# First raw-engine version of a residual depthwise causal convolution followed by a residual 256-step GRU, hand-synchronised over five engines

A Trainium2 kernel in raw Bass, reviewed for correctness before it was run.

## The reference

~~~python
import numpy as np
import jax
import jax.numpy as jnp
def _softmax(x, axis=-1):
    return jax.nn.softmax(x, axis=axis)
def _gelu(x):
    return jax.nn.gelu(x, approximate=True)
def _silu(x):
    return jax.nn.silu(x)
def _sigmoid(x):
    return jax.nn.sigmoid(x)
def _layernorm(x, axis=-1, eps=1e-05):
    m = jnp.mean(x, axis=axis, keepdims=True)
    v = jnp.var(x, axis=axis, keepdims=True)
    return (x - m) / jnp.sqrt(v + eps)
def _scatter_add(tgt, idx, src, axis=0):
    return tgt.at[idx].add(src)
def _segment_sum(src, seg, n):
    return jax.ops.segment_sum(src, seg, n)
kernel_name = 'mk_cond_resid_d2_seqx_r4_ea204d'
def setup_inputs(seed: int=0):
    np.random.seed(seed)
    _w = jnp.asarray
    def _rec_inputs():
        import jax
        import jax.numpy as jnp
        _rk = jax.random.key(seed)
        x = -0.000125 + 0.9999 * jax.random.normal(jax.random.fold_in(_rk, 1), (16, 256, 512), jnp.float32)
        _lenS = 256 - jax.random.randint(jax.random.fold_in(_rk, 7), (16,), 0, max(1, 256 // 4) + 1, jnp.int32)
        _lenS2 = 256 - jax.random.randint(jax.random.fold_in(_rk, 8), (16,), 0, max(1, 256 // 4) + 1, jnp.int32)
        cond_2048 = 0.000782532 + 0.100527 * jax.random.normal(jax.random.fold_in(_rk, 11), (16, 512), jnp.float32)
        return (x, cond_2048)
    x, cond_2048 = _rec_inputs()
    def _L0_cond_setup():
        import jax, jax.numpy as jnp
        import numpy as np
        key = jax.random.key(seed)
        k1, k2 = jax.random.split(key)
        B, T, C, K = (4, 1024, 512, 4)
        x = jax.random.normal(k1, (B, T, C), dtype=jnp.float32)
        w = jax.random.normal(k2, (K, 1, C), dtype=jnp.float32) * 0.1
        return {'x': x, 'w': w}
    _L0_cond_all = _L0_cond_setup()
    _L0_cond_in = {k: v for k, v in _L0_cond_all.items() if k in ()}
    del _L0_cond_all
    def _L1_cond_setup():
        import jax, jax.numpy as jnp
        import numpy as np
        B, T, D = (16, 128, 512)
        key = jax.random.key(seed)
        k0, k1, k2, k3 = jax.random.split(key, 4)
        scale = 1.0 / np.sqrt(D)
        return {'initial_state': jax.random.normal(k0, (B, D), jnp.float32), 'inputs': jax.random.normal(k1, (B, T, D), jnp.float32), 'W_ih': jax.random.normal(k2, (D, 3 * D), jnp.float32) * scale, 'W_hh': jax.random.normal(k3, (D, 3 * D), jnp.float32) * scale, 'b_ih': jnp.zeros((3 * D,), jnp.float32), 'b_hh': jnp.zeros((3 * D,), jnp.float32)}
    _L1_cond_all = _L1_cond_setup()
    _L1_cond_in = {k: v for k, v in _L1_cond_all.items() if k in ('W_ih', 'W_hh', 'b_ih', 'b_hh')}
    del _L1_cond_all
    return {'x': x, 'cond_2048': cond_2048, 'L1_cond_W_ih': _L1_cond_in['W_ih'], 'L1_cond_W_hh': _L1_cond_in['W_hh'], 'L1_cond_b_ih': _L1_cond_in['b_ih'], 'L1_cond_b_hh': _L1_cond_in['b_hh']}
def reference(x, cond_2048, L1_cond_W_ih, L1_cond_W_hh, L1_cond_b_ih, L1_cond_b_hh):
    import jax
    import jax.numpy as jnp
    def _L0_cond_ref(x, w):
        import jax, jax.numpy as jnp
        import numpy as np
        K = w.shape[0]
        C = x.shape[-1]
        y = jax.lax.conv_general_dilated(x, w, window_strides=(1,), padding=[(K - 1, 0)], dimension_numbers=('NHC', 'HIO', 'NHC'), feature_group_count=C)
        return y
    def _L1_cond_ref(initial_state, inputs, W_ih, W_hh, b_ih, b_hh):
        import jax, jax.numpy as jnp
        import numpy as np
        B, T, D = (16, 128, 512)
        def cell(h, x):
            gi = x @ W_ih + b_ih
            gh = h @ W_hh + b_hh
            i_r, i_z, i_n = jnp.split(gi, 3, axis=-1)
            h_r, h_z, h_n = jnp.split(gh, 3, axis=-1)
            r = jax.nn.sigmoid(i_r + h_r)
            z = jax.nn.sigmoid(i_z + h_z)
            n = jnp.tanh(i_n + r * h_n)
            h_new = (1.0 - z) * n + z * h
            return (h_new, h_new)
        xs = jnp.swapaxes(inputs, 0, 1)
        _, hs = jax.lax.scan(cell, initial_state, xs)
        return jnp.swapaxes(hs, 0, 1)
    x = x + _L0_cond_ref(x, cond_2048[:, None, :])
    x = x + _L1_cond_ref(cond_2048, x, L1_cond_W_ih, L1_cond_W_hh, L1_cond_b_ih, L1_cond_b_hh)
    return x
_drawn_inputs = setup_inputs
def setup_inputs(seed=0):
    import zlib
    import numpy as np
    out = dict(_drawn_inputs(seed))
    spreads = {'L1_cond_b_ih': (0.0, 0.1), 'L1_cond_b_hh': (0.0, 0.1)}
    factors = {}
    for name, (base, spread) in spreads.items():
        noise = np.random.default_rng([zlib.crc32(name.encode()), seed]).standard_normal(out[name].shape)
        drawn = base * np.exp(spread * noise) if base else spread * noise
        out[name] = jnp.asarray(drawn.astype(out[name].dtype))
    for name, factor in factors.items():
        out[name] = (out[name] * factor).astype(out[name].dtype)
    return out
~~~

## The kernel

A first version; none has passed the check yet.

The kernel keeps the 512 features as 128 partitions by 4 chunks. It computes x plus its 16-tap causal convolution on VectorE, two blocks of time steps ahead of the recurrence. TensorE and ScalarE prepare the input projections one block ahead. Each GRU step multiplies h by W_hh into four 32-partition strips of one PSUM bank, brings the result back with 32x32 vector transposes, and forms n's argument and the new h with interleaved two-element scans. GpSimd adds h into a four-slot ring of x1, and the sync engine stores each finished block while later blocks run.

~~~python
import concourse.bass as bass
from concourse import mybir
from contextlib import ExitStack
F32 = mybir.dt.float32
ALU = mybir.AluOpType
ACT = mybir.ActivationFunctionType
P = 128
J, C, D = 4, 4, 32
B, T, F = 16, 256, 512
K = 16
R, Z, N = 0, 1, 2
CB = C * B
BLOCKS = [4, 4, 8] + [16] * 15
STARTS = [sum(BLOCKS[:k]) for k in range(len(BLOCKS))]
NB = len(BLOCKS)
TB = max(BLOCKS)
RING = 4
def build(nc, x, cond, w_ih, w_hh, b_ih, b_hh, out):
    assert sum(BLOCKS) == T and J * D == P
    ctx = ExitStack()
    with ctx:
        def sb(name, shape):
            return ctx.enter_context(nc.sbuf_tensor(name, shape, F32))
        def pb(name):
            return ctx.enter_context(nc.psum_tensor(name, [P, 512], F32))
        def sem(name):
            return ctx.enter_context(nc.semaphore(name))
        xs = sb("xs", [P, C, (K - 1 + T) * B])
        x1 = sb("x1", [P, RING, C, TB * B])
        wih = sb("wih", [P, C, 3 * C, P])
        whh = sb("whh", [P, C, 3 * F])
        cnd = sb("cnd", [P, C, B])
        bih = sb("bih", [P, 3 * C])
        bhh = sb("bhh", [P, 3 * C])
        bsum = sb("bsum", [P, 3 * C])
        bhn = sb("bhn", [P, C, B])
        girz = sb("girz", [P, 2, 2, C, TB * B])
        gin = sb("gin", [P, 2, C, TB * B, 2])
        rp = sb("rp", [P, CB, 2])
        an = sb("an", [P, CB, 2])
        zcp = sb("zcp", [P, CB, 2])
        nzh = sb("nzh", [P, CB, 2])
        hp = sb("hp", [P, 2, CB, 2])
        gt = sb("gt", [P, 3, P])
        ur = sb("ur", [P, CB])
        uz = sb("uz", [P, CB])
        zz = sb("zz", [P, CB])
        pg = pb("pg")
        pgi = [pb(f"pgi{i}") for i in range(2)]
        s_wih, s_whh, s_small, s_xl = sem("s_wih"), sem("s_whh"), sem("s_small"), [sem(f"s_xl{i}") for i in range(2)]
        s_out = sem("s_out")
        s_init = sem("s_init")
        s_bias = sem("s_bias")
        s_cv = sem("s_cv")
        s_gi = sem("s_gi")
        s_ev = sem("s_ev")
        s_gh = sem("s_gh")
        s_tr = sem("s_tr")
        s_ur = sem("s_ur")
        s_hn = sem("s_hn")
        s_uz = sem("s_uz")
        s_r = sem("s_r")
        s_zc = sem("s_zc")
        s_z = sem("s_z")
        s_zh = sem("s_zh")
        s_an = sem("s_an")
        s_n = sem("s_n")
        s_h = sem("s_h")
        s_o = sem("s_o")
        block = ctx.enter_context(nc.Block())
        def h_of(t):
            return hp[:, (t + 1) % 2, :, 1]
        step_of = [(k, t - STARTS[k]) for k in range(NB) for t in range(STARTS[k], STARTS[k] + BLOCKS[k])]
        NCV = C * K
        NU = 3 * C
        def share(total, n, i):
            return range(total * i // n, total * (i + 1) // n)
        @block.sync
        def _(sp):
            sp.dma_start(cnd[:, :, :], cond).then_inc(s_small, 16)
            sp.dma_start(bih[:, :], b_ih).then_inc(s_small, 16)
            sp.dma_start(bhh[:, :], b_hh).then_inc(s_small, 16)
            for k in range(NB):
                a, n = STARTS[k], BLOCKS[k]
                if k >= 2:
                    sp.wait_ge(s_xl[k % 2], 16 * (k // 2))
                sp.dma_start(xs[:, :, (K - 1 + a) * B:(K - 1 + a + n) * B],
                             x[:, :, a * B:(a + n) * B]).then_inc(s_xl[k % 2], 16)
            for k in range(NB):
                a, n = STARTS[k], BLOCKS[k]
                sp.wait_ge(s_o, a + n)
                sp.dma_start(out[:, :, a * B:(a + n) * B], x1[:, k % RING, :, 0:n * B]).then_inc(s_out, 16)
            sp.wait_ge(s_out, 16 * NB)
        @block.gpsimd
        def _(pool):
            pool.memset(xs[:, :, 0:(K - 1) * B], 0.0).then_inc(s_init, 1)
            pool.memset(rp[:, :, :], 0.0).then_inc(s_init, 1)
            pool.memset(zcp[:, :, :], 0.0).then_inc(s_init, 1)
            for t in range(T):
                k, i = step_of[t]
                pool.wait_ge(s_z, t + 1)
                if t:
                    pool.wait_ge(s_h, t + 1)
                pool.tensor_tensor(nzh[:, :, 1], zz[:, :], h_of(t - 1), ALU.mult).then_inc(s_zh, 1)
                pool.wait_ge(s_h, t + 2)
                o = x1[:, k % RING, :, i * B:(i + 1) * B]
                pool.tensor_tensor(o, o, h_of(t).rearrange("p (c b) -> p c b", c=C), ALU.add).then_inc(s_o, 1)
        @block.tensor
        def _(pe):
            def product(k, q):
                n = BLOCKS[k] * B
                u, c = divmod(q, C)
                v = NU * k + u
                if c == 0 and v >= 2:
                    pe.wait_ge(s_ev, v - 1)
                if q == 0:
                    pe.wait_ge(s_cv, NCV * (k + 1))
                m = pe.matmul(pgi[v % 2][:, 0:n], wih[:, c, u, :], x1[:, k % RING, c, 0:n],
                              start=c == 0, stop=c == C - 1)
                if c == C - 1:
                    m.then_inc(s_gi, 1)
            pe.wait_ge(s_wih, 16)
            for q in range(NU * C):
                product(0, q)
            pe.wait_ge(s_whh, 16)
            pe.wait_ge(s_bias, 9)
            for t in range(T):
                pe.wait_ge(s_h, t + 1)
                for c in range(C):
                    for j in range(J):
                        m = pe.matmul(pg[D * j:D * j + B, 0:3 * P].rearrange("p (g n) -> p g n", g=3),
                                      hp[:, t % 2, B * c:B * (c + 1), 1],
                                      whh[:, c, :].rearrange("p (g j n) -> p j g n", g=3, j=J)[:, j],
                                      start=c == 0, stop=c == C - 1)
                m.then_inc(s_gh, 1)
                k, i = step_of[t]
                if k + 1 < NB:
                    for q in share(NU * C, BLOCKS[k], i):
                        product(k + 1, q)
        @block.scalar
        def _(act):
            act.dma_start(wih[:, :, :, :], w_ih).then_inc(s_wih, 16)
            act.dma_start(whh[:, :, :], w_hh).then_inc(s_whh, 16)
            act.wait_ge(s_bias, 9)
            def copy(k, u):
                n = BLOCKS[k] * B
                v = NU * k + u
                g, c = divmod(u, C)
                act.wait_ge(s_gi, v + 1)
                o = gin[:, k % 2, c, 0:n, 1] if g == N else girz[:, k % 2, g, c, 0:n]
                act.activation(o, pgi[v % 2][:, 0:n], ACT.Identity, bias=bsum[:, u:u + 1]).then_inc(s_ev, 1)
            for u in range(NU):
                copy(0, u)
            for t in range(T):
                k, i = step_of[t]
                act.wait_ge(s_ur, t + 1)
                act.activation(rp[:, :, 1], ur[:, :], ACT.Sigmoid).then_inc(s_r, 1)
                act.wait_ge(s_uz, t + 1)
                act.activation(zz[:, :], uz[:, :], ACT.Sigmoid).then_inc(s_z, 1)
                act.activation(zcp[:, :, 1], uz[:, :], ACT.Sigmoid, scale=-1.0).then_inc(s_zc, 1)
                act.wait_ge(s_an, t + 1)
                act.activation(nzh[:, :, 0], an[:, :, 1], ACT.Tanh).then_inc(s_n, 1)
                if k + 1 < NB:
                    n = BLOCKS[k]
                    for u in range(NU):
                        if (u + 1) * C - 1 in share(NU * C, n, i):
                            copy(k + 1, u)
        @block.vector
        def _(dve):
            trs = [0]
            def conv(k, q):
                a, n = STARTS[k], BLOCKS[k]
                tap, c = divmod(q, C)
                if q == 0:
                    dve.wait_ge(s_xl[k % 2], 16 * (k // 2 + 1))
                    if k >= RING:
                        dve.wait_ge(s_out, 16 * (k - RING + 1))
                if tap:
                    dve.wait_ge(s_cv, NCV * k + q - C + 1)
                o = x1[:, k % RING, c, 0:n * B]
                add = o if tap else xs[:, c, (K - 1 + a) * B:(K - 1 + a + n) * B]
                dve.scalar_tensor_tensor(o, xs[:, c, (a + tap) * B:(a + tap + n) * B], cnd[:, c, tap:tap + 1],
                                         add, ALU.mult, ALU.add).then_inc(s_cv, 1)
            def transpose(g):
                dve.transpose(gt[:, g, :], pg[:, g * P:(g + 1) * P]).then_inc(s_tr, 1)
                trs[0] += 1
                return trs[0]
            def product(g):
                return gt[:, g, :].rearrange("p (c r) -> p c r", c=C)[:, :, 0:B]
            dve.wait_ge(s_small, 48)
            dve.memset(pg[:, :], 0.0).then_inc(s_bias, 1)
            dve.tensor_tensor(bsum[:, 0:2 * C], bih[:, 0:2 * C], bhh[:, 0:2 * C], ALU.add).then_inc(s_bias, 1)
            dve.tensor_copy(bsum[:, 2 * C:], bih[:, 2 * C:]).then_inc(s_bias, 1)
            dve.memset(bhn[:, :, :], 0.0).then_inc(s_bias, 1)
            dve.wait_ge(s_bias, 4)
            for c in range(C):
                dve.tensor_scalar(bhn[:, c, :], bhn[:, c, :], bhh[:, 2 * C + c:2 * C + c + 1], None,
                                  ALU.add).then_inc(s_bias, 1)
            dve.tensor_copy(zz[:, :], zz[:, :]) if 0 else dve.memset(an[:, :, :], 0.0).then_inc(s_bias, 1)
            dve.wait_ge(s_init, 3)
            dve.tensor_copy(h_of(-1), cnd[:, :, :].rearrange("p c b -> p (c b)")).then_inc(s_h, 1)
            for k in range(2):
                for q in range(NCV):
                    conv(k, q)
            for t in range(T):
                k, i = step_of[t]
                todo = list(share(NCV, BLOCKS[k], i)) if k + 2 < NB else []
                early = todo[:(3 * len(todo) + 3) // 4]
                for q in early:
                    conv(k + 2, q)
                at = slice(i * B, (i + 1) * B)
                dve.wait_ge(s_gh, t + 1)
                nr = transpose(R)
                nn = transpose(N)
                nz = transpose(Z)
                if i == 0:
                    dve.wait_ge(s_ev, NU * (k + 1))
                dve.wait_ge(s_tr, nr)
                dve.tensor_tensor(ur[:, :].rearrange("p (c b) -> p c b", c=C), product(R),
                                  girz[:, k % 2, R, :, at], ALU.add).then_inc(s_ur, 1)
                dve.wait_ge(s_tr, nn)
                dve.tensor_tensor(gin[:, k % 2, :, at, 0], product(N), bhn[:, :, :], ALU.add).then_inc(s_hn, 1)
                dve.wait_ge(s_tr, nz)
                dve.tensor_tensor(uz[:, :].rearrange("p (c b) -> p c b", c=C), product(Z),
                                  girz[:, k % 2, Z, :, at], ALU.add).then_inc(s_uz, 1)
                dve.wait_ge(s_r, t + 1)
                dve.wait_ge(s_hn, t + 1)
                for c in range(C):
                    s = slice(c * B, (c + 1) * B)
                    m = dve.tensor_tensor_scan(an[:, s, :].rearrange("p n s -> p (n s)"),
                                               rp[:, s, :].rearrange("p n s -> p (n s)"),
                                               gin[:, k % 2, c, at, :].rearrange("p n s -> p (n s)"),
                                               0.0, ALU.mult, ALU.add)
                m.then_inc(s_an, 1)
                for q in todo[len(early):]:
                    conv(k + 2, q)
                dve.wait_ge(s_n, t + 1)
                dve.wait_ge(s_zc, t + 1)
                dve.wait_ge(s_zh, t + 1)
                if t:
                    dve.wait_ge(s_o, t)
                dve.tensor_tensor_scan(hp[:, (t + 1) % 2, :, :].rearrange("p n s -> p (n s)"),
                                       zcp[:, :, :].rearrange("p n s -> p (n s)"),
                                       nzh[:, :, :].rearrange("p n s -> p (n s)"),
                                       0.0, ALU.mult, ALU.add).then_inc(s_h, 1)
def kernel(x, cond_2048, L1_cond_W_ih, L1_cond_W_hh, L1_cond_b_ih, L1_cond_b_hh):
    import numpy as np
    import concourse.bacc as bacc
    from concourse.bass_utils import run_bass_kernel_spmd
    def rows(a):
        return np.ascontiguousarray(np.asarray(a).reshape(J, C, D, -1).transpose(0, 2, 1, 3).reshape(P, C, -1))
    def bias(b):
        return np.ascontiguousarray(np.asarray(b).reshape(3, J, C, D).transpose(1, 3, 0, 2).reshape(P, 3 * C))
    w_ih = rows(L1_cond_W_ih).reshape(P, C, 3, J, C, D).transpose(0, 1, 2, 4, 3, 5).reshape(P, C, 3 * C, P)
    arrays = {
        "x": rows(np.asarray(x).transpose(2, 1, 0).reshape(F, T * B)),
        "cond": rows(np.asarray(cond_2048).T),
        "w_ih": np.ascontiguousarray(w_ih),
        "w_hh": rows(L1_cond_W_hh),
        "b_ih": bias(L1_cond_b_ih),
        "b_hh": bias(L1_cond_b_hh),
    }
    nc = bacc.Bacc("TRN2", target_bir_lowering=False, num_devices=1)
    args = [nc.dram_tensor(n, a.shape, F32, kind="ExternalInput").ap() for n, a in arrays.items()]
    out = nc.dram_tensor("out", (P, C, T * B), F32, kind="ExternalOutput").ap()
    build(nc, *args, out)
    r = run_bass_kernel_spmd(nc, [arrays], core_ids=[0])
    got = r.results[0]["out"].reshape(J, D, C, T, B).transpose(4, 3, 0, 2, 1)
    return np.ascontiguousarray(got.reshape(B, T, F))
~~~

## The check

The check is the build for the chip, then a run in the instruction-level simulator with its race detector on. The run must end, and the outputs must be finite and agree with the reference within bounds. The ways it can end:

A. it passes
B. a data race: two accesses to the same memory (SBUF, PSUM or DRAM) that nothing orders, a PSUM bank conflict among them
C. a semaphore race: a wait that different increments can meet, or an increment or clear that is not ordered with a wait and can change what the wait sees
D. deadlock or hang: instructions wait on each other for ever, whether the build finds the cycle, the simulator stops, or the run times out
E. NaN or inf turns up in an output or on the way
F. wrong values: finite, but they differ from the reference by more than the check allows
G. a read of memory that was never written or still holds another tile's data, or an access out of bounds
H. the build refuses the kernel: no space, an operand or instruction that the hardware rules do not allow, or a check of the builder such as low-precision accumulation
I. the chip stops the program with an error

## The review, before the run

**Layout and maths: safe.**
- Feature f = 128j + 32c + d sits at partition 32j + d, chunk c. `rows`, `bias`, the `w_ih` permutation and the final transpose all agree with this.
- The step product puts batch b at partition 32j + b, column 128g + 32c + d. The block transpose then gives `gt[32j+d, g, 32c+b]`, and `product(g)` takes `[:, :, 0:B]`.
- Tap `tap` reads time a + tap - 15, which is the causal convolution.
- With zeros in slot 0 of `rp` and `zcp`, the scans give r*h_n + i_n and (1-z)*n + z*h.

**Space and first reads: safe.** SBUF use is about 170 KiB per partition, under the usable 208. `pg`, `pgi0` and `pgi1` take one bank each. Rows 16–31 of each `pg` strip are read by the transpose, and the opening memset zeroes them. The `xs` padding, `rp` and `zcp` are covered by `dve.wait_ge(s_init, 3)`.

**PSUM: safe.**
- The four `start` groups in `pg` lie in different quadrants. The Trainium skill's PSUM page makes written-bit clearing per bank and quadrant, so interleaving them over c is legal.
- PE rewrites `pg` only after `s_h >= t+1`, which follows the transposes of step t-1.
- `pgi[v%2]` is reused after `s_ev >= v-1`, meaning copy v-2 is done.

**Recurrence buffers: safe.**
- Scan t overwrites h(t-2). PE's read is closed by `s_gh`, and GpSimd's reads by `s_zh` and `dve.wait_ge(s_o, t)`.
- `zz`, `uz`, `ur`, `rp`, `zcp` and `an` are each closed by a wait before the next write.
- ScalarE and GpSimd write `nzh` slots 0 and 1 at the same time. The elements are disjoint, so only a detector that used bounding ranges would object.
- Same-engine reads are guarded: the `s_tr` values are 3t+1, 3t+2 and 3t+3, `s_hn` guards the scan, and tap q waits for q-4 through `s_cv`.

**Deadlock: none found.** Conv(k+1) and its 64 increments finish in block k-1, before PE needs them. Each ScalarE copy in the step loop follows a tanh that depends only on PE work issued earlier.

**Input DMAs: safe.** Loads alternate over two `s_xl` semaphores. SP waits for load k-2 before it issues load k, so each semaphore has one load in flight. `s_small` is only waited on at its full 48.

**Output DMAs: least trusted.** Every store increments the single `s_out`. SP issues store k after `sp.wait_ge(s_o, a + n)` and never waits for store k-1. VectorE relies on intermediate values before it reuses a ring slot: `dve.wait_ge(s_out, 16 * (k - RING + 1))`.

The first such wait is conv(4) at t = 8, which needs `s_out >= 16` to mean that store 0 has finished reading slot 0.
- Store 0 is issued after `s_o >= 4`, and store 1 after `s_o >= 8`.
- The eighth `s_o` increment needs only VectorE's scan at t = 7, which comes before the wait at t = 8. Nothing holds store 1 back until that wait has passed.
- No engine has waited on `s_out` earlier, so store 0 is not known to be complete when store 1 is issued.
- Both stores can therefore be in flight, and 16 can be reached with increments from store 1, such as 15 + 1.

The pattern repeats in later blocks. The wait in block k for 16(k-1) proves store k-3 done before store k-1 is issued, but it does not prove store k-2 done.

The Trainium skill's DMA page says that completion is not FIFO per issuing engine, and that two in-flight DMAs sharing a semaphore can satisfy an intermediate wait early. Real timing is generous, since store 0 has four steps of lead, so the values would probably be right. A detector that follows ordering rather than timing should still object. Two alternating semaphores, as for the loads, would close it. The kernel passes if the detector treats stores from one queue as ordered.

**Numerics: safe.** Everything is fp32, and sigmoid(-u) replaces 1 - z.

Chances: A 0.30, B 0.07, C 0.51, D 0.02, E 0.01, F 0.04, G 0.01, H 0.03, I 0.01

Forecast: C

## The result

The version failed with a semaphore race.

~~~text
SemaphoreRace: SP (I-92) increments semaphore 105:s_out from 16 to 32 and is not ordered after DVE (I-9778)'s wait for it >= 16, which can be met by SP (I-90) (incremented it to 16) and also by this update: on hardware the wait may pass after either.
~~~

## The repair

A later version passed the same check. Against the failing version:

~~~diff
--- before.py
+++ after.py
@@ -35,7 +35,7 @@
         bsum = sb("bsum", [P, 3 * C])
         bhn = sb("bhn", [P, C, B])
         girz = sb("girz", [P, 2, 2, C, TB * B])
-        gin = sb("gin", [P, 2, C, TB * B, 2])
+        gin = sb("gin", [P, 2, TB, CB, 2])
         rp = sb("rp", [P, CB, 2])
         an = sb("an", [P, CB, 2])
         zcp = sb("zcp", [P, CB, 2])
@@ -47,8 +47,8 @@
         zz = sb("zz", [P, CB])
         pg = pb("pg")
         pgi = [pb(f"pgi{i}") for i in range(2)]
-        s_wih, s_whh, s_small, s_xl = sem("s_wih"), sem("s_whh"), sem("s_small"), [sem(f"s_xl{i}") for i in range(2)]
-        s_out = sem("s_out")
+        s_wih, s_whh, s_small, s_xl = sem("s_wih"), sem("s_whh"), sem("s_small"), [sem(f"s_xl{k}") for k in range(NB)]
+        s_out = [sem(f"s_out{k}") for k in range(NB)]
         s_init = sem("s_init")
         s_bias = sem("s_bias")
         s_cv = sem("s_cv")
@@ -82,15 +82,14 @@
             sp.dma_start(bhh[:, :], b_hh).then_inc(s_small, 16)
             for k in range(NB):
                 a, n = STARTS[k], BLOCKS[k]
-                if k >= 2:
-                    sp.wait_ge(s_xl[k % 2], 16 * (k // 2))
                 sp.dma_start(xs[:, :, (K - 1 + a) * B:(K - 1 + a + n) * B],
-                             x[:, :, a * B:(a + n) * B]).then_inc(s_xl[k % 2], 16)
+                             x[:, :, a * B:(a + n) * B]).then_inc(s_xl[k], 16)
             for k in range(NB):
                 a, n = STARTS[k], BLOCKS[k]
                 sp.wait_ge(s_o, a + n)
-                sp.dma_start(out[:, :, a * B:(a + n) * B], x1[:, k % RING, :, 0:n * B]).then_inc(s_out, 16)
-            sp.wait_ge(s_out, 16 * NB)
+                sp.dma_start(out[:, :, a * B:(a + n) * B], x1[:, k % RING, :, 0:n * B]).then_inc(s_out[k], 16)
+            for k in range(NB):
+                sp.wait_ge(s_out[k], 16)
         @block.gpsimd
         def _(pool):
             pool.memset(xs[:, :, 0:(K - 1) * B], 0.0).then_inc(s_init, 1)
@@ -147,8 +146,11 @@
                 v = NU * k + u
                 g, c = divmod(u, C)
                 act.wait_ge(s_gi, v + 1)
-                o = gin[:, k % 2, c, 0:n, 1] if g == N else girz[:, k % 2, g, c, 0:n]
-                act.activation(o, pgi[v % 2][:, 0:n], ACT.Identity, bias=bsum[:, u:u + 1]).then_inc(s_ev, 1)
+                if g == N:
+                    o = gin[:, k % 2, 0:BLOCKS[k], c * B:(c + 1) * B, 1]
+                else:
+                    o = girz[:, k % 2, g, c, 0:n].rearrange("p (t b) -> p t b", b=B)
+                act.activation(o, pgi[v % 2][:, 0:n].rearrange("p (t b) -> p t b", b=B), ACT.Identity, bias=bsum[:, u:u + 1]).then_inc(s_ev, 1)
             for u in range(NU):
                 copy(0, u)
             for t in range(T):
@@ -172,9 +174,9 @@
                 a, n = STARTS[k], BLOCKS[k]
                 tap, c = divmod(q, C)
                 if q == 0:
-                    dve.wait_ge(s_xl[k % 2], 16 * (k // 2 + 1))
+                    dve.wait_ge(s_xl[k], 16)
                     if k >= RING:
-                        dve.wait_ge(s_out, 16 * (k - RING + 1))
+                        dve.wait_ge(s_out[k - RING], 16)
                 if tap:
                     dve.wait_ge(s_cv, NCV * k + q - C + 1)
                 o = x1[:, k % RING, c, 0:n * B]
@@ -196,7 +198,7 @@
             for c in range(C):
                 dve.tensor_scalar(bhn[:, c, :], bhn[:, c, :], bhh[:, 2 * C + c:2 * C + c + 1], None,
                                   ALU.add).then_inc(s_bias, 1)
-            dve.tensor_copy(zz[:, :], zz[:, :]) if 0 else dve.memset(an[:, :, :], 0.0).then_inc(s_bias, 1)
+            dve.memset(an[:, :, :], 0.0).then_inc(s_bias, 1)
             dve.wait_ge(s_init, 3)
             dve.tensor_copy(h_of(-1), cnd[:, :, :].rearrange("p c b -> p (c b)")).then_inc(s_h, 1)
             for k in range(2):
@@ -219,19 +221,17 @@
                 dve.tensor_tensor(ur[:, :].rearrange("p (c b) -> p c b", c=C), product(R),
                                   girz[:, k % 2, R, :, at], ALU.add).then_inc(s_ur, 1)
                 dve.wait_ge(s_tr, nn)
-                dve.tensor_tensor(gin[:, k % 2, :, at, 0], product(N), bhn[:, :, :], ALU.add).then_inc(s_hn, 1)
+                dve.tensor_tensor(gin[:, k % 2, i, :, 0].rearrange("p (c b) -> p c b", c=C), product(N), bhn[:, :, :],
+                                  ALU.add).then_inc(s_hn, 1)
                 dve.wait_ge(s_tr, nz)
                 dve.tensor_tensor(uz[:, :].rearrange("p (c b) -> p c b", c=C), product(Z),
                                   girz[:, k % 2, Z, :, at], ALU.add).then_inc(s_uz, 1)
                 dve.wait_ge(s_r, t + 1)
                 dve.wait_ge(s_hn, t + 1)
-                for c in range(C):
-                    s = slice(c * B, (c + 1) * B)
-                    m = dve.tensor_tensor_scan(an[:, s, :].rearrange("p n s -> p (n s)"),
-                                               rp[:, s, :].rearrange("p n s -> p (n s)"),
-                                               gin[:, k % 2, c, at, :].rearrange("p n s -> p (n s)"),
-                                               0.0, ALU.mult, ALU.add)
-                m.then_inc(s_an, 1)
+                dve.tensor_tensor_scan(an[:, :, :].rearrange("p n s -> p (n s)"),
+                                       rp[:, :, :].rearrange("p n s -> p (n s)"),
+                                       gin[:, k % 2, i, :, :].rearrange("p n s -> p (n s)"),
+                                       0.0, ALU.mult, ALU.add).then_inc(s_an, 1)
                 for q in todo[len(early):]:
                     conv(k + 2, q)
                 dve.wait_ge(s_n, t + 1)
~~~

## Which parts matter

Each of these was run through the same check:

- the repair without its part at lines 199 to 199 (from `dve.tensor_copy(zz[:, :], zz[:, :]) if 0 else dve.memset(an[:, :, :], `) of the failing version: passed the check
- only the part of the repair at lines 38 to 38 (from `gin = sb("gin", [P, 2, C, TB * B, 2])`) of the failing version: was refused by the build ("IndexError: slice (Some(0), Some(128), None) for dimension 3 is out of range [0, 64] for [128, 2, 16, 64, 2] /   line 266, in kernel: build(nc, *args, out) /   line 140, in build: @block.scalar")
- only the part of the repair at lines 150 to 177 (from `o = gin[:, k % 2, c, 0:n, 1] if g == N else girz[:, k % 2, g, c, 0:n]`) of the failing version: was refused by the build ("IndexError: slice (Some(0), Some(8), None) for dimension 2 is out of range [0, 4] for [128, 2, 4, 256, 2] /   line 269, in kernel: build(nc, *args, out) /   line 140, in build: @block.scalar")
- only the part of the repair at lines 222 to 234 (from `dve.tensor_tensor(gin[:, k % 2, :, at, 0], product(N), bhn[:, :, :], A`) of the failing version: was refused by the build ("AssertionError: tensor_tensor free size mismatch: AP[0] has 256 elements per partition, AP[1] has 64 elements per partition /   line 264, in kernel: build(nc, *args, out) /   line 168, in build: @block.vector")
- the repair without its part at lines 38 to 38 (from `gin = sb("gin", [P, 2, C, TB * B, 2])`) of the failing version: was refused by the build ("IndexError: slice (Some(0), Some(8), None) for dimension 2 is out of range [0, 4] for [128, 2, 4, 256, 2] /   line 266, in kernel: build(nc, *args, out) /   line 139, in build: @block.scalar")
- the repair without its part at lines 150 to 177 (from `o = gin[:, k % 2, c, 0:n, 1] if g == N else girz[:, k % 2, g, c, 0:n]`) of the failing version: was refused by the build ("IndexError: slice (Some(0), Some(128), None) for dimension 3 is out of range [0, 64] for [128, 2, 16, 64, 2] /   line 263, in kernel: build(nc, *args, out) /   line 139, in build: @block.scalar")

## Why

**The fault.** All eighteen stores increment one semaphore: `sp.dma_start(out[:, :, a * B:(a + n) * B], x1[:, k % RING, :, 0:n * B]).then_inc(s_out, 16)`. VectorE reads intermediate values of it as "store k - RING is done": `dve.wait_ge(s_out, 16 * (k - RING + 1))`.

**The two updates in the message.** Only SP increments `s_out`, by 16 per store, starting from 0. The update to 16 (I-90) is therefore store 0, and the update from 16 to 32 (I-92) is store 1.

**The wait in the message.** A wait for 16 needs k - RING + 1 = 1, so it belongs to `conv(4, 0)`. Blocks 0 and 1 cover t = 0 to 7. Block 2 starts at t = 8, where `share(64, 8, 0)` gives q = 0 to 7. `early` is the first six of these, so the wait stands at the very start of step 8 in VectorE's program, directly after `conv(4, 0)`'s wait on `s_xl`.

**Why nothing orders them.**
- Store 1 waits for `s_o >= 8`.
- The eighth `s_o` increment is GpSimd's add for t = 7, which needs `s_h >= 9`, given by VectorE's scan of t = 7.
- That scan stands before the wait in VectorE's program. Once it and GpSimd's add have ended, store 1 may be issued whether or not the wait has passed.
- SP issues store 1 without waiting for store 0.

The value 16 can thus be reached while increments of both stores are arriving. Passing the wait does not prove that ring slot 0 has been read out before `conv(4, ...)` overwrites it.

**What removes it.** Three edits belong together:
- `s_out = [sem(f"s_out{k}") for k in range(NB)]`;
- the store's `.then_inc(s_out[k], 16)`, with the final loop `sp.wait_ge(s_out[k], 16)`;
- VectorE's `dve.wait_ge(s_out[k - RING], 16)`.

Each semaphore now receives one store's 16 and nothing else, so the wait can be met only by the store whose slot is about to be reused. This is a cure: the ordering that the slot's reuse needs now exists.

**What has nothing to do with it.**
- The edit of the line containing `if 0 else dve.memset(an[:, :, :], 0.0)` is irrelevant: the repair without it passed.
- The new `gin` shape, the three-dimensional ScalarE copy, the N-gate addition and the single scan in place of four form one change of layout. No line of it touches `s_out`.
- Runs that kept or dropped one piece of that layout change were refused with shape errors. They show only that the pieces depend on each other, and they reach no verdict on the race.
- The part at lines 150 to 177 also holds the changed conv waits, so its refusal does not judge those waits either.

**What is not settled.** No run applied the `s_out` edits alone, or the rest without them. That they suffice follows from the message and the code and is not run.

The `s_xl` change is likewise untested by itself. The old code waited for load k-2 before issuing load k, and the message does not name `s_xl`. Whether the checker would have reported it later is not shown.

## On a chip

It could do harm. The Trainium skill's page "DMA: Bandwidth & Descriptors" says each engine adds its own part of the 16, that two DMAs in flight on one semaphore can satisfy an intermediate wait early, and that stale data from this was seen on trn2 in one test program. Here 15 increments of store 0 and one of store 1 would let `conv(4, ...)` overwrite x1 bytes still to be stored, but store 0's four-step lead in the code makes that unlikely, and no chip run is shown.

## The review in hindsight

The review forecast the right letter and named the semaphore, the wait and both stores. The deciding step was asking what holds store 1 back: "Nothing holds store 1 back until that wait has passed." It checked this by tracing `s_o >= 8` to the scan of t = 7, which precedes the wait in VectorE's order. It also rightly separated likely timing from proven order.

One sentence is wrong in detail: "The wait in block k for 16(k-1) proves store k-3 done before store k-1 is issued". Store k-1 is not ordered after the wait in block k; that gap is the race itself. The wait that precedes store k-1 is the one in block k-1, for 16(k-2). The conclusion that store k-2 is unproven still holds.

Its proposed cure of two alternating semaphores differs from the repair and is not run. By the code it would order the updates: for k from 2 to 15, store k follows the wait in block k for store k-2, and after block 15 the code has no further intermediate wait on the stores.

## What to carry to other kernels

When several DMAs increment one semaphore and another engine waits for an intermediate multiple of 16, ask whether the next DMA is issued only after that wait, or at least after the previous DMA's completion. Trace the issue condition back through every engine; a producer step that merely precedes the wait does not order the DMA after it. In the repair each store has a semaphore of its own, so no other store can meet the wait; where a semaphore is reused by later DMAs, the same question has to be asked again for each reuse. A wait for the sum of all the increments that a semaphore ever receives cannot be met early in this way.
